# A change to a kernel

A Trainium2 kernel in raw Bass. Each change is traced through the code before it is run; then its result is given, and at the end why.

## The inputs

From the reference program:

~~~python
kernel_name = 'mk_perceiver_d1_seqx_r4_b5f116'
~~~

The reference program's inputs, by name, type and shape:

~~~text
x: float32 [2, 256, 256]
ctx_1024: float32 [2, 4096, 256]
mask_1x1xSxS2_bk0: bool [1, 1, 256, 4096]
L0_xattn_wq: float32 [256, 256]
L0_xattn_wk: float32 [256, 256]
L0_xattn_wv: float32 [256, 256]
L0_xattn_wo: float32 [256, 256]
L0_attn_Wq: float32 [256, 256]
L0_attn_bq: float32 [256]
L0_attn_Wk: float32 [256, 256]
L0_attn_bk: float32 [256]
L0_attn_Wv: float32 [256, 256]
L0_attn_bv: float32 [256]
L0_ffn_gate_w: float32 [256, 8]
L0_ffn_gate_up_w: float32 [8, 256, 1024]
L0_ffn_down_w: float32 [8, 512, 256]
~~~

## The kernel

This version passes the check below. Parts that the changes do not touch are left out, as marked.

~~~python
from contextlib import ExitStack
import concourse.bass as bass
from concourse import mybir
F32 = mybir.dt.float32
F32R = mybir.dt.float32r
BF16 = mybir.dt.bfloat16
I32 = mybir.dt.int32
U8 = mybir.dt.uint8
ALU = mybir.AluOpType
ACT = mybir.ActivationFunctionType
AX = mybir.AxisListType.X
P = 128
B, Q, E, S = 2, 256, 256, 4096
H, D = 16, 16
NH = B * H
T = B * Q // P
KIN = E // P
CK = 512
NC = S // CK
KT = S // P
UNITS = 8
UK = S // UNITS
UT = UK // P
STEPS = NH * UNITS
GROUP = 16
NE, F = 8, 512
FT = F // P
PARTS = 3
STACK = 6 * D
ROWS = STACK + PARTS
LEAD_A = 14
LEAD_B = 3
PE_UNITS = (5, 7)
DVE_UNITS = (2,)
POOL_UNITS = tuple(u for u in range(UNITS) if u not in PE_UNITS + DVE_UNITS)
MASK_SLICE = len(POOL_UNITS) * UT * Q // NC
BIG = 3.0e38
EPS = 1e-5
SLOTS = 4
LOADS = 6
def perceiver_block(nc, x, ctx_in, mask_q, mask_k, wq, wk, wv, wo, sq, bq, sk, bk, sv, bv, gate_w, up_w, down_w, out):
    k_parts = nc.dram_tensor("k_parts", (PARTS, NH, D, S), BF16, kind="Internal").ap()
    q_parts = nc.dram_tensor("q_parts", (PARTS, NH, D, Q), BF16, kind="Internal").ap()
    with ExitStack() as ctx:
        def sb(name, shape, dt=F32):
            return ctx.enter_context(nc.sbuf_tensor(name, shape, dt))
        def sem(name):
            return ctx.enter_context(nc.semaphore(name))
        V = sb("V", [P, NH, KT, D])
# ... lines 50 to 52 left out
        xnT = sb("xnT", [P, KIN, B * Q])
# ... lines 54 to 57 left out
        O = sb("O", [P, NH, Q // P, D + 1])
# ... lines 59 to 72 left out
        w_g = sb("w_g", [P, KIN, NE])
        rank = sb("rank", [P, NE])
        lg = sb("lg", [P, 8, T, NE])
        tk = sb("tk", [P, 8, T])
        wgt = sb("wgt", [P, NE, T])
        with ExitStack() as phase:
            def of_phase(name, shape, dt=F32):
                return phase.enter_context(nc.sbuf_tensor(name, shape, dt))
# ... lines 81 to 86 left out
        with ExitStack() as phase:
            def of_phase(name, shape, dt=F32):
                return phase.enter_context(nc.sbuf_tensor(name, shape, dt))
# ... lines 90 to 102 left out
        with ExitStack() as phase:
            def of_phase(name, shape, dt=F32):
                return phase.enter_context(nc.sbuf_tensor(name, shape, dt))
# ... lines 106 to 113 left out
        V_flat = V[:].rearrange("p h k d -> p (h k d)")
        half = H * KT * D
        w_raw = V_flat[:, half:half + 2 * KIN * E].rearrange("p (w a n) -> p w a n", w=2, a=KIN)
        raw_q = V_flat[:, half + 2560:half + 4608].bitcast(U8).rearrange("p (t k) -> p t k", t=Q // P)
        raw_k = V_flat[:, half + 4608:half + 6656].bitcast(U8).rearrange("p (k q) -> p k q", k=KT)
        raw_k_flat = V_flat[:, half + 4608:half + 6656].bitcast(U8)
        mask_int_flat = mask_int[:].rearrange("p u k q -> p (u k q)")
        oT = w_q
        unused = qp[:, 0]
        up_sb = V_flat[:, 0:2 * KIN * 2 * F].rearrange("p (s a n) -> p s a n", s=2, a=KIN)
        down_sb = V_flat[:, 4096:4096 + 2 * FT * E].rearrange("p (s a n) -> p s a n", s=2, a=FT)
        self_w = V_flat[:, 6144:6144 + 3 * KIN * E].rearrange("p (w a n) -> p w a n", w=3, a=KIN)
        at = half
        q2T = V_flat[:, at:at + 1024].rearrange("p (a t) -> p a t", a=KIN)
        k2T = V_flat[:, at + 1024:at + 2048].rearrange("p (a t) -> p a t", a=KIN)
        v2 = V_flat[:, at + 2048:at + 3072].rearrange("p (t e) -> p t e", t=T)
        attn = V_flat[:, at + 3072:at + 4096].rearrange("p (t e) -> p t e", t=T)
# ... lines 131 to 136 left out
        ps_a = ctx.enter_context(nc.psum_tensor("ps_a", [P, 2, 512], F32))
        ps_b = ctx.enter_context(nc.psum_tensor("ps_b", [P, 2, 1024], F32))
        ps_v = ctx.enter_context(nc.psum_tensor("ps_v", [P, 512], F32))
        ps_m = ctx.enter_context(nc.psum_tensor("ps_m", [P, 512], F32))
        BANK = [ps_a[:, 0, :], ps_a[:, 1, :], ps_b[:, 0, 0:512], ps_b[:, 0, 512:1024],
# ... lines 142 to 145 left out
        mask_q_in, mask_k_in, self_in, out_done = (sem(n) for n in ("mask_q_in", "mask_k_in", "self_in", "out_done"))
# ... lines 147 to 153 left out
        var_ready, rstd_ready, xn_ready, xnT_ps, xnT_ready = (sem(n) for n in ("var_ready", "rstd_ready", "xn_ready", "xnT_ps", "xnT_ready"))
        masks_ready = sem("masks_ready")
        k_ps, kh_ready, km_ready, v_ps = (sem(n) for n in ("k_ps", "kh_ready", "km_ready", "v_ps"))
        w_high_ready, w_split, ctx_high_ready, ctx_split = (sem(n) for n in ("w_high_ready", "w_split", "ctx_high_ready", "ctx_split"))
# ... lines 158 to 167 left out
        gate_ps, gate_sub, gate_exp = sem("gate_ps"), sem("gate_sub"), sem("gate_exp")
        xnT_high_ready, xnT_split = sem("xnT_high_ready"), sem("xnT_split")
# ... lines 170 to 172 left out
        block = ctx.enter_context(nc.Block())
        def all_chunks(eng, chunk, after_first, after_q, before_last=lambda: None):
            with eng.Fori(0, NC // 2) as i:
                for c in range(2):
                    chunk(c, i)
            after_first()
            for c in range(NC, NC + 2):
                chunk(c, 0)
            after_q()
            with eng.Fori(0, NC // 2 - 2) as i:
                for c in range(NC + 2, NC + 4):
                    chunk(c, i)
            before_last()
            for c in range(2 * NC - 2, 2 * NC):
                chunk(c, 0)
        FIRST, LAST = UNITS, STEPS - 3 * UNITS
        @block.sync
        def _(sp):
# ... lines 191 to 197 left out
            sp.dma_start(xs[:], x.rearrange("(t p) e -> p t e", p=P)).then_inc(x_in, 16)
            sp.dma_start(raw_k, mask_k.rearrange("(t p) q -> p t q", p=P)).then_inc(mask_k_in, 16)
            sp.dma_start(raw_q, mask_q.rearrange("(t p) k -> p t k", p=P)).then_inc(mask_q_in, 16)
            sp.dma_start(w_q[:], wq).then_inc(wq_in, 16)
            sp.dma_start(w_o[:], wo).then_inc(wo_in, 16)
            sp.dma_start(bias_qk[:, 0, :], bq).then_inc(small_in, 16)
            sp.dma_start(bias_qk[:, 1, :], bk).then_inc(small_in, 16)
            sp.dma_start(bias_v[:], bv.rearrange("(o e) -> o e", o=1)).then_inc(small_in, 16)
            sp.dma_start(w_g[:], gate_w.rearrange("(a p) n -> p a n", p=P)).then_inc(small_in, 16)
            def serve_chunk(c, i):
                b, j = c // NC, c % 2
                if c < 2 * NC - 2:
                    sp.wait_ge(ctx_split, i * 2 + (c + 1))
                    sp.dma_start(ctx_raw[:, j], ctx_in[i * 2 + (c + 2)]).then_inc(ctx_in_s[j], 16)
                for e in range(2):
                    sp.wait_ge(kl_ready[e], i * 2 + (c + 2))
                    rows = k_parts[:, b * H + e * 8:b * H + e * 8 + 8].rearrange("a h d k -> (h d) a k")
                    sp.dma_start(rows[:, :, bass.ds(i * (2 * CK) + (c % NC) * CK, CK)], kp[:, j, e]).then_inc(k_out[b][j], 16)
            def load_stacks(n, slot):
                sp.dma_start(kst[slot][0:48, :], k_parts[0:3, n]).then_inc(stack_in[slot], 16)
                sp.dma_start(kst[slot][48:80, :], k_parts[0:2, n]).then_inc(stack_in[slot], 16)
                sp.dma_start(kst[slot][80:96, :], k_parts[0, n]).then_inc(stack_in[slot], 16)
                sp.dma_start(qst[0:48, slot, :], q_parts[0:1, n].broadcast_to([3, D, Q])).then_inc(stack_in[slot], 16)
                sp.dma_start(qst[48:80, slot, :], q_parts[1:2, n].broadcast_to([2, D, Q])).then_inc(stack_in[slot], 16)
                sp.dma_start(qst[80:96, slot, :], q_parts[2, n]).then_inc(stack_in[slot], 16)
            def serve_q():
                for e in range(KIN):
                    sp.wait_ge(q_split, e + 1)
                    for a in range(PARTS):
                        to = q_parts[a].rearrange("(b h) d q -> (h d) b q", b=B)[e * P:(e + 1) * P]
                        sp.dma_start(to, qp[:, a, e, :].rearrange("p (b q) -> p b q", b=B)).then_inc(q_out, 16)
            def load_first():
                sp.wait_ge(q_out, 16 * PARTS * KIN)
                for j in range(2):
                    sp.wait_ge(k_out[0][j], 16 * NC + 1)
                for n in range(2):
                    load_stacks(n, n)
# ... lines 235 to 245 left out
            def load_up(e, s):
                sp.dma_start(up_sb[:, s], up_w[e]).then_inc(up_in[s], 16)
            def load_down(e, s):
                sp.dma_start(down_sb[:, s], down_w[e].rearrange("(a p) n -> p a n", p=P)).then_inc(down_in[s], 16)
# ... lines 250 to 255 left out
            with sp.Fori(0, NE // 2 - 1) as i:
                for s in range(2):
# ... lines 258 to 261 left out
                    load_down(e, s)
            sp.wait_ge(summed, NE * T + 1)
            sp.dma_start(out.rearrange("(t p) e -> p t e", p=P), xs[:]).then_inc(out_done, 16)
            sp.wait_ge(out_done, 16)
        @block.gpsimd
        def _(pool):
# ... lines 268 to 276 left out
            def rstds(n):
                pool.wait_ge(var_ready, n + 1)
                pool.tensor_tensor(rstd[:], var_eps[:], neg_half[:], ALU.pow).then_inc(rstd_ready, 1)
# ... lines 280 to 292 left out
            with pool.Fori(0, B * NC // 2) as i:
                for j in range(2):
                    for e in range(2):
                        pool.wait_ge(km_ready, i * 4 + (2 * j + e + 1))
                        pool.tensor_tensor(kp[:, j, e, 2, :], rest[:, e, :], kp[:, j, e, 1, :],
                                           ALU.subtract).then_inc(kl_ready[e], 1)
            pool.wait_ge(v_ps, 2 * B * NC)
            for e in range(2):
                pool.wait_ge(kl_ready[e], B * NC + 1)
            pool.memset(Vh[:], 0.0).then_inc(vh_set, 1)
            pool.wait_ge(vh_set, 1)
            pool.memset(Vh[:, :, :, D:D + 1], 1.0).then_inc(vh_set, 1)
            pool.wait_ge(vh_set, 2)
            pool.memset(kst_late[STACK:ROWS, :, :], 1.0).then_inc(ones_set, 1)
            pool.wait_ge(ones_set, 2)
            pool.wait_ge(masks_ready, 2 * NC + 2)
            with pool.Fori(0, NH) as n:
                for u in range(UNITS):
                    if u in POOL_UNITS:
                        pool.wait_ge(exp_done, n * UNITS + (u + 1))
                        tile = probs[:, u % 4, :]
                        keep = mask_int[:, POOL_UNITS.index(u)].rearrange("p k q -> p (k q)")
                        pool.tensor_tensor(tile.bitcast(I32), tile.bitcast(I32), keep, ALU.mult).then_inc(pool_masked, 1)
            rstds(1)
            def low_weights(base, e):
                s = e % 2
                pool.wait_ge(up_high_ready, base + (e + 1))
                pool.tensor_tensor(up_low[:, s], up_sb[:, s], up_high[:, s].bitcast(F32), ALU.subtract).then_inc(up_split, 1)
                pool.wait_ge(down_high_ready, base + (e + 1))
                pool.tensor_tensor(down_low[:, s], down_sb[:, s], down_high[:, s].bitcast(F32),
                                   ALU.subtract).then_inc(down_split, 1)
            low_weights(0, 0)
            rstds(2)
# ... lines 326 to 330 left out
        def _(act):
            act.wait_ge(consts, 1)
            act.activation(ident_bf[:], ident[:], ACT.Copy).then_inc(consts, 1)
            def high_chunk(c, i):
                j = c % 2
                act.wait_ge(ctx_in_s[j], i * 16 + 16 * (c // 2 + 1))
                act.activation(ctx_high[:, j], ctx_raw[:, j], ACT.Copy).then_inc(ctx_high_ready, 1)
            def split_k(c, i):
                b, j = c // NC, c % 2
# ... lines 340 to 343 left out
                for e in range(2):
                    act.wait_ge(k_ps, i * 4 + (2 * c + e + 1))
                    act.activation(kp[:, j, e, 0, :], BANK[e], ACT.Copy).then_inc(kh_ready, 1)
                for e in range(2):
                    act.wait_ge(k_rest, i * 4 + (2 * c + e + 2))
                    act.activation(kp[:, j, e, 1, :], rest[:, e, :], ACT.Copy).then_inc(km_ready, 1)
                if b == 0:
                    part = bass.ds(i * (2 * MASK_SLICE) + c * MASK_SLICE, MASK_SLICE)
                    act.activation(mask_int_flat[:, part], raw_k_flat[:, bass.ds(
                        i * (2 * MASK_SLICE) + (c * MASK_SLICE + len(PE_UNITS + DVE_UNITS) * UT * Q), MASK_SLICE)],
                        ACT.Copy).then_inc(masks_ready, 1)
                if c < 2 * NC - 2:
                    act.wait_ge(v_ps, i * 4 + 2 * (c + 1))
                    high_chunk(c + 2, i)
            for w, arrived in enumerate((wk_in, wv_in)):
                act.wait_ge(arrived, 16)
                act.activation(w_high[:, w], w_raw[:, w], ACT.Copy).then_inc(w_high_ready, 1)
                high_chunk(w, 0)
            act.wait_ge(mask_k_in, 16)
            def turn_x():
                for k in range(T // 2):
                    act.wait_ge(xnT_ps, 2 * (k + 1))
                    act.activation(xnT[:, :, k * 2 * P:(k + 1) * 2 * P].rearrange("p a (t q) -> p t a q", t=2),
                                   BANK[6 + k].rearrange("p (t a q) -> p t a q", t=2, a=KIN), ACT.Copy).then_inc(xnT_ready, 2)
            def high_q():
                for e in range(KIN):
                    act.wait_ge(q_ps, e + 1)
                    act.activation(qp[:, 0, e, :], BANK[6 + e], ACT.Copy, scale=float(D) ** -0.5).then_inc(q_high, 1)
            all_chunks(act, split_k, turn_x, high_q)
            def copy_xnT(n, first_bank):
                for t in range(T):
                    act.wait_ge(xnT_ps, T * n + t + 1)
                    act.activation(xnT[:, :, t * P:(t + 1) * P],
                                   BANK[first_bank + t][:, 0:E].rearrange("p (a q) -> p a q", a=KIN),
                                   ACT.Copy).then_inc(xnT_ready, 1)
            def copy_vh(n, p):
                act.activation(Vh[:, p, :, 0:D], V[:, n], ACT.Copy).then_inc(vh_ready, 1)
            def exp_unit(base, g):
                act.wait_ge(b_ps, base + g + 1)
                if g >= 4:
                    act.wait_ge(pv_done, base + (g - 3))
                act.activation(probs[:, g % 4, :], ps_b[:, g % 2, :], ACT.Exp).then_inc(exp_done, 1)
            def copy_rows(base, n):
                act.wait_ge(rows_ps, base + n + 1)
                act.activation(qst[STACK:ROWS, n % SLOTS, :], max_rows, ACT.Copy).then_inc(rows_ready, 1)
            def copy_oT(base, n):
                act.wait_ge(pv_done, base * UNITS + UNITS * (n + 1))
                if n >= 2:
                    act.wait_ge(o_ps, base + (n - 1))
                act.activation(oT[:, n % 2, :], ps_v[:, 0:Q], ACT.Copy).then_inc(oT_ready, 1)
            for b in range(2):
                act.wait_ge(v_stored[b], 2 * NC + 1)
# ... lines 396 to 402 left out
            def step(base, heads, s):
                if s % UNITS == 0 and s > 0:
                    copy_oT(heads, s // UNITS - 1)
                if s % UNITS == 4 and s // UNITS + 1 < NH:
                    copy_rows(heads, s // UNITS + 1)
                if s + LEAD_B < STEPS:
                    exp_unit(base, s + LEAD_B)
                if s % UNITS == 6 and s // UNITS + 1 < NH:
                    n = s // UNITS + 1
                    if n >= 2:
                        act.wait_ge(pv_done, base + UNITS * (n - 1))
                    copy_vh(heads + n, n % 2)
# ... lines 415 to 423 left out
            def high_up(base, e):
                s = e % 2
                act.wait_ge(up_in[s], base * 8 + 16 * (e // 2 + 1))
                if e >= 2:
                    act.wait_ge(up_ps, base * FT + FT * (e - 1))
                act.activation(up_high[:, s], up_sb[:, s], ACT.Copy).then_inc(up_high_ready, 1)
            def high_down(base, e):
                s = e % 2
                act.wait_ge(down_in[s], base * 8 + 16 * (e // 2 + 1))
                if e >= 2:
                    act.wait_ge(down_ps, base * T + T * (e - 1))
                act.activation(down_high[:, s], down_sb[:, s], ACT.Copy).then_inc(down_high_ready, 1)
            for t in range(T):
                act.wait_ge(aT_ps, t + 1)
                act.activation(aT[:, t, :], BANK[t][:, 0:E], ACT.Copy).then_inc(aT_ready, 1)
            high_up(0, 0)
            high_down(0, 0)
# ... lines 441 to 447 left out
            for t in range(T):
                act.wait_ge(s2_ready, t + 1)
                act.activation(p2[:, t, :], s2[:, t, :], ACT.Exp, bias=tk[:, 1, t:t + 1],
                               accum_out=tk[:, 2, t:t + 1]).then_inc(p2_ready, 1)
            for t in range(T):
                act.wait_ge(p2T_ps, t + 1)
                act.activation(p2T[:, t, :], BANK[t][:, 256:384], ACT.Copy).then_inc(p2T_ready, 1)
            high_up(0, 1)
            high_down(0, 1)
            copy_xnT(2, 0)
            act.wait_ge(gate_sub, 1)
            act.activation(lg[:, 1], lg[:, 0], ACT.Exp).then_inc(gate_exp, 1)
            for t in range(T):
                act.wait_ge(xnT_ready, 2 * T + t + 1)
            act.activation(xnT_high[:], xnT[:], ACT.Copy).then_inc(xnT_high_ready, 1)
            def gates(base, e):
                for f in range(FT):
                    act.wait_ge(up_ps, base * FT + (FT * e + f + 1))
                    act.activation(silu[:, f % 2, :], BANK[2 * (f % 2)], ACT.Silu).then_inc(silu_ready, 1)
                    act.wait_ge(hid_ready, base * FT + (FT * e + f + 1))
                    act.activation(hid_high[:, e % 2, f, :], hid[:, f % 2, :], ACT.Copy).then_inc(hid_high_ready, 1)
            gates(0, 0)
            with act.Fori(0, NE // 2 - 1) as i:
# ... lines 471 to 476 left out
        def _(dve):
            count = [0]
            def link(ins):
                count[0] += 1
                ins.then_inc(dve_own, 1)
                dve.wait_ge(dve_own, count[0])
            def mark(ins):
                count[0] += 1
                ins.then_inc(dve_own, 1)
            def layer_norm(n):
                for t in range(T):
                    mark(dve.bn_stats(stats[:, t, :], xs[:, t, :]))
                dve.wait_ge(dve_own, count[0])
                for t in range(T):
                    mark(dve.bn_aggr(mean_var[:, t, :], stats[:, t, :]))
                dve.wait_ge(dve_own, count[0])
                dve.tensor_scalar(var_eps[:], mean_var[:, :, 1], EPS, None, ALU.add).then_inc(var_ready, 1)
                dve.wait_ge(rstd_ready, n + 1)
                for t in range(T):
                    dve.tensor_scalar(xn[:, t, :], xs[:, t, :], mean_var[:, t, 0:1], rstd[:, t:t + 1],
                                      ALU.subtract, ALU.mult).then_inc(xn_ready, 1)
            for j in range(2):
                dve.sem_inc(v_stored[j], 1)
            dve.sem_inc(k_rest, 1)
            dve.sem_inc(summed, 1)
            def low_chunk(c, i):
                dve.wait_ge(ctx_high_ready, i * 2 + (c + 1))
                dve.tensor_tensor(ctx_low[:, c % 2], ctx_raw[:, c % 2], ctx_high[:, c % 2].bitcast(F32),
                                  ALU.subtract).then_inc(ctx_split, 1)
            def store_kv(c, i):
                b, j = c // NC, c % 2
                for e in range(2):
                    dve.wait_ge(kh_ready, i * 4 + (2 * c + e + 1))
                    dve.wait_ge(kl_ready[e], i * 2 + (c + 1))
                    dve.tensor_tensor(rest[:, e, :], BANK[e], kp[:, j, e, 0, :],
                                      ALU.subtract).then_inc(k_rest, 1)
                for v in range(2):
                    dve.wait_ge(v_ps, i * 4 + (2 * c + v + 1))
                    to = V[:, b * H:(b + 1) * H, bass.ds(i * 8 + (4 * (c % NC) + 2 * v), 2), :]
                    dve.tensor_copy(to, BANK[2 + 2 * j + v].rearrange("p (k h d) -> p h k d", k=2, h=H)
                                    ).then_inc(v_stored[j], 1)
                if c < 2 * NC - 2:
                    low_chunk(c + 2, i)
                if b == 0:
                    keys = bass.ds(i * (2 * CK) + c * CK, CK)
                    dve.tensor_scalar(mask_bias[:, :, keys], raw_q[:, :, keys], BIG, -BIG, ALU.mult,
                                      ALU.add).then_inc(masks_ready, 1)
            for w in range(2):
                dve.wait_ge(w_high_ready, w + 1)
                dve.tensor_tensor(w_low[:, w], w_raw[:, w], w_high[:, w].bitcast(F32), ALU.subtract).then_inc(w_split, 1)
                low_chunk(w, 0)
            dve.wait_ge(x_in, 16)
            layer_norm(0)
            dve.wait_ge(mask_k_in, 16)
            pe_tiles = slice(0, len(PE_UNITS) * UT)
            dve.tensor_scalar(mask_turned[:].rearrange("p u k q -> p (u k) q"), raw_k[:, pe_tiles, :], BIG, -BIG,
                              ALU.mult, ALU.add).then_inc(masks_ready, 1)
            dve_tiles = slice(len(PE_UNITS) * UT, len(PE_UNITS + DVE_UNITS) * UT)
            dve.tensor_copy(mask_keep[:].rearrange("p u k q -> p (u k) q"), raw_k[:, dve_tiles, :]).then_inc(masks_ready, 1)
            dve.wait_ge(mask_q_in, 16)
            def split_q():
                for e in range(KIN):
                    dve.wait_ge(q_high, e + 1)
                    rest_q = xn[:, 2 * e:2 * e + 2, :].rearrange("p t e -> p (t e)")
                    link(dve.scalar_tensor_tensor(rest_q, BANK[6 + e], float(D) ** -0.5, qp[:, 0, e, :],
                                                  ALU.mult, ALU.subtract))
                    link(dve.tensor_copy(qp[:, 1, e, :], rest_q))
                    dve.tensor_tensor(qp[:, 2, e, :], rest_q, qp[:, 1, e, :], ALU.subtract).then_inc(q_split, 1)
            all_chunks(dve, store_kv, lambda: dve.wait_ge(masks_ready, 2 * NC + 2), split_q)
            for n in range(NE):
                ins = dve.memset(rank[:, n:n + 1], float(NE - n))
            mark(ins)
            mark(dve.memset(ones_row[:], 1.0))
            def maxima(base, a, t):
                u, n = a % UNITS, a // UNITS
                dve.wait_ge(a_ps, base * 2 + (2 * a + t + 1))
                dve.sem_inc(tiles_seen, 1)
                dve.tensor_tensor_reduce(unused[:, t, :], ps_a[:, t, :], mask_bias[:, t, u * UK:(u + 1) * UK],
                                         1.0, -BIG, ALU.add, ALU.max,
                                         unit_max[:, n % 2, t, u:u + 1]).then_inc(a_max, 1)
            def negate_max(heads, n, part):
                p = n % 2
                if part == 0:
                    dve.wait_ge(a_max, heads * 16 + 16 * (n + 1))
                    dve.tensor_reduce(head_max[:, p, :], unit_max[:, p], AX, ALU.max).then_inc(chain, 1)
                    return
                dve.wait_ge(chain, heads * 4 + (4 * n + part))
                if part == 1:
                    dve.tensor_scalar(any_kept[:, heads + n, :], head_max[:, p, :], -1e38, None, ALU.is_gt)
                    dve.tensor_scalar(neg_parts[:, p, :, 0], head_max[:, p, :], -1.0, None, ALU.mult).then_inc(chain, 1)
                elif part == 2:
                    dve.scalar_tensor_tensor(neg_rest[:, p, :], head_max[:, p, :], -1.0, neg_parts[:, p, :, 0],
                                             ALU.mult, ALU.subtract).then_inc(chain, 1)
                elif part == 3:
                    dve.tensor_copy(neg_parts[:, p, :, 1], neg_rest[:, p, :]).then_inc(chain, 1)
                else:
                    dve.tensor_tensor(neg_parts[:, p, :, 2], neg_rest[:, p, :], neg_parts[:, p, :, 1],
                                      ALU.subtract).then_inc(neg_ready, 1)
            def mask_unit(base, g, part):
                keep = mask_keep[:, DVE_UNITS.index(g % UNITS)].rearrange("p k q -> p (k q)")
                cols = slice(part * UT * Q // 2, (part + 1) * UT * Q // 2)
                if part == 0:
                    dve.wait_ge(exp_done, base + g + 1)
                dve.scalar_tensor_tensor(probs[:, g % 4, cols], probs[:, g % 4, cols], BIG, keep[:, cols], ALU.min,
                                         ALU.mult).then_inc(dve_masked, 1)
            def store_o(heads, n):
                dve.wait_ge(o_ps, heads + n + 1)
                dve.tensor_copy(O[:, heads + n, :, :], o_cols[:, :, 0:D + 1]).then_inc(o_stored, 1)
# ... lines 585 to 590 left out
            def step(base, heads, s):
                for t in range(2):
                    if s + LEAD_A < STEPS:
                        maxima(base, s + LEAD_A, t)
                    part = 2 * (s % UNITS) + t - 3
                    if 0 <= part < 5 and s // UNITS + 1 < NH:
                        negate_max(heads, s // UNITS + 1, part)
                    g = s + 1 + t
                    if g < STEPS and g % UNITS in DVE_UNITS:
                        mask_unit(base, g, 1 - t)
                if s % UNITS == 2 and s >= UNITS:
                    store_o(heads, s // UNITS - 1)
# ... lines 603 to 614 left out
            for b in range(B):
                for t in range(2):
                    dve.tensor_tensor(attn[:, 2 * b + t, :].rearrange("p (h d) -> p h d", h=H),
                                      O[:, b * H:(b + 1) * H, t, 0:D],
                                      norm[:, b * H:(b + 1) * H, t:t + 1].broadcast_to([P, H, D]),
                                      ALU.mult).then_inc(attn_ready, 1)
            for t in range(T):
                dve.wait_ge(wo_ps, t + 1)
# ... lines 623 to 630 left out
            for t in range(T):
                dve.wait_ge(s2_ps, t + 1)
                link(dve.tensor_tensor_reduce(s2[:, t, :], BANK[4 + t][:, 0:P], group_b, 1.0, -BIG,
                                              ALU.add, ALU.max, tk[:, 0, t:t + 1]))
                dve.tensor_scalar(tk[:, 1, t:t + 1], tk[:, 0, t:t + 1], -1.0, None, ALU.mult).then_inc(s2_ready, 1)
            dve.wait_ge(p2_ready, T)
            link(dve.reciprocal(tk[:, 3, :], tk[:, 2, :]))
            for t in range(T):
                dve.wait_ge(o2_ps, t + 1)
                mark(dve.scalar_tensor_tensor(xs[:, t, :], BANK[4 + t][:, 256:512], tk[:, 3, t:t + 1], xs[:, t, :],
                                              ALU.mult, ALU.add))
            dve.wait_ge(dve_own, count[0])
            layer_norm(2)
            def wide(col):
                return col.rearrange("p (t o) -> p t o", o=1).broadcast_to([P, T, NE])
            ranks = rank[:].rearrange("p (o n) -> p o n", o=1).broadcast_to([P, T, NE])
            logits = ps_m[:, 0:T * NE].rearrange("p (t n) -> p t n", t=T)
            dve.wait_ge(gate_ps, 1)
            link(dve.tensor_reduce(tk[:, 4, :], logits, AX, ALU.max))
            dve.tensor_tensor(lg[:, 0], logits, wide(tk[:, 4, :]), ALU.subtract).then_inc(gate_sub, 1)
            dve.wait_ge(gate_exp, 1)
            link(dve.tensor_reduce(tk[:, 5, :], lg[:, 1], AX, ALU.add))
            link(dve.reciprocal(tk[:, 5, :], tk[:, 5, :]))
            link(dve.tensor_tensor(lg[:, 2], lg[:, 1], wide(tk[:, 5, :]), ALU.mult))
            def pick(values, best, chosen):
                link(dve.tensor_reduce(tk[:, best, :], values, AX, ALU.max))
                link(dve.tensor_tensor(lg[:, 3], values, wide(tk[:, best, :]), ALU.is_equal))
                link(dve.tensor_tensor(lg[:, 3], lg[:, 3], ranks, ALU.mult))
                link(dve.tensor_reduce(tk[:, 4, :], lg[:, 3], AX, ALU.max))
                link(dve.tensor_tensor(chosen, lg[:, 3], wide(tk[:, 4, :]), ALU.is_equal))
            pick(lg[:, 2], 6, lg[:, 4])
            link(dve.scalar_tensor_tensor(lg[:, 5], lg[:, 4], -2.0, lg[:, 2], ALU.mult, ALU.add))
            pick(lg[:, 5], 7, lg[:, 6])
            link(dve.tensor_tensor(tk[:, 5, :], tk[:, 6, :], tk[:, 7, :], ALU.add))
            link(dve.reciprocal(tk[:, 5, :], tk[:, 5, :]))
            link(dve.tensor_tensor(lg[:, 4], lg[:, 4], lg[:, 6], ALU.add))
            link(dve.tensor_tensor(lg[:, 4], lg[:, 4], lg[:, 2], ALU.mult))
            link(dve.tensor_tensor(wgt[:].rearrange("p n t -> p t n"), lg[:, 4], wide(tk[:, 5, :]), ALU.mult))
            def hidden(base, e):
                for f in range(FT):
                    dve.wait_ge(silu_ready, base * FT + (FT * e + f + 1))
                    dve.tensor_tensor(hid[:, f % 2, :], silu[:, f % 2, :], BANK[2 * (f % 2) + 1],
                                      ALU.mult).then_inc(hid_ready, 1)
                    dve.wait_ge(hid_high_ready, base * FT + (FT * e + f + 1))
                    dve.tensor_tensor(hid_low[:, e % 2, f, :], hid[:, f % 2, :], hid_high[:, e % 2, f, :].bitcast(F32),
                                      ALU.subtract).then_inc(hid_split, 1)
            def add_expert(base, e):
                for t in range(T):
                    dve.wait_ge(down_ps, base * T + (T * e + t + 1))
                    dve.scalar_tensor_tensor(xs[:, t, :], BANK[4 + t][:, 0:E], wgt[:, base + e, t:t + 1],
                                             xs[:, t, :], ALU.mult, ALU.add).then_inc(summed, 1)
            dve.wait_ge(xnT_high_ready, 1)
            dve.tensor_tensor(xnT_low[:], xnT[:], xnT_high[:].bitcast(F32), ALU.subtract).then_inc(xnT_split, 1)
            hidden(0, 0)
            with dve.Fori(0, NE // 2 - 1) as i:
                for j in range(2):
                    hidden(i * 2, j + 1)
                    add_expert(i * 2, j)
            hidden(0, NE - 1)
            add_expert(0, NE - 2)
            add_expert(0, NE - 1)
        @block.tensor
        def _(pe):
            def transpose_xn(n, first_bank):
                for t in range(T):
                    pe.wait_ge(xn_ready, T * n + t + 1)
                    for a in range(KIN):
                        ins = pe.transpose(BANK[first_bank + t][:, a * P:(a + 1) * P], xn[:, t, a * P:(a + 1) * P],
                                           ident[:])
                    ins.then_inc(xnT_ps, 1)
            def product(out, high, low, to_high, to_low, start, stop):
                pe.matmul(out, high, to_high, start=start, stop=False)
                pe.matmul(out, high, to_low, start=False, stop=False)
                return pe.matmul(out, low, to_high, start=False, stop=stop)
            def project_kv(c, i):
# ... lines 706 to 708 left out
                for e in range(2):
                    for a in range(KIN):
                        cols = slice(e * P, (e + 1) * P)
                        ins = product(BANK[e], w_high[:, 0, a, cols], w_low[:, 0, a, cols],
                                      ctx_high[:, j, a, :], ctx_low[:, j, a, :], a == 0, a == KIN - 1)
                    ins.then_inc(k_ps, 1)
                pe.wait_ge(v_stored[j], i * 2 + (2 * (c // 2) + 1))
                for v in range(2):
                    for k in range(2):
                        for a in range(KIN):
                            keys = slice((2 * v + k) * P, (2 * v + k + 1) * P)
                            ins = product(BANK[2 + 2 * j + v][:, k * E:(k + 1) * E],
                                          ctx_high[:, j, a, keys], ctx_low[:, j, a, keys],
                                          w_high[:, 1, a, :], w_low[:, 1, a, :], a == 0, a == KIN - 1)
                    ins.then_inc(v_ps, 1)
            def turn_x():
                for t in range(T):
                    pe.wait_ge(xn_ready, t + 1)
                    for a in range(KIN):
                        at = ((t % 2) * KIN + a) * P
                        ins = pe.transpose(BANK[6 + t // 2][:, at:at + P], xn[:, t, a * P:(a + 1) * P], ident[:])
                    ins.then_inc(xnT_ps, 1)
            def project_q():
                pe.wait_ge(wq_in, 16)
                pe.wait_ge(xnT_ready, T)
                for e in range(KIN):
                    for a in range(KIN):
                        ins = pe.matmul(BANK[6 + e], w_q[:, a, e * P:(e + 1) * P], xnT[:, a, :],
                                        start=(a == 0), stop=(a == KIN - 1))
                    ins.then_inc(q_ps, 1)
            pe.wait_ge(w_split, 2)
            pe.wait_ge(consts, 1)
            all_chunks(pe, project_kv, turn_x, project_q)
            def scores_for_max(base, a, t):
                n, u = a // UNITS, a % UNITS
                slot = n % SLOTS
                if u == 0 and t == 0:
                    pe.wait_ge(stack_in[slot], base * (16 * LOADS // (SLOTS * UNITS)) + 16 * LOADS * (n // SLOTS + 1))
                if a >= 1:
                    pe.wait_ge(a_max, base * 2 + (2 * a + t - 1))
                pe.matmul(ps_a[:, t, :], qst[0:STACK, slot, t * P:(t + 1) * P],
                          kst[slot][0:STACK, u * UK:(u + 1) * UK], start=True, stop=True).then_inc(a_ps, 1)
            def turn_max(heads, n):
                pe.wait_ge(neg_ready, heads + n + 1)
                if n >= 2:
                    pe.wait_ge(o_stored, heads + (n - 1))
                for t in range(2):
                    ins = pe.matmul(ps_m[STACK:STACK + PARTS, t * P:(t + 1) * P], neg_parts[:, n % 2, t, 0:PARTS],
                                    ident_bf[:], start=True, stop=True)
                ins.then_inc(rows_ps, 1)
# ... lines 759 to 778 left out
            def values(base, heads, g):
                n, u = g // UNITS, g % UNITS
                if u in POOL_UNITS:
                    masked = n * len(POOL_UNITS) + POOL_UNITS.index(u) + 1
                    pe.wait_ge(pool_masked, heads * len(POOL_UNITS) + masked)
                elif u in DVE_UNITS:
                    masked = n * len(DVE_UNITS) + DVE_UNITS.index(u) + 1
                    pe.wait_ge(dve_masked, heads * 2 * len(DVE_UNITS) + 2 * masked)
                else:
                    pe.wait_ge(exp_done, base + (g + 1))
# ... lines 789 to 796 left out
            def fold_o(heads, n):
                pe.wait_ge(oT_ready, heads + n + 1)
                for t in range(2):
                    ins = pe.matmul(o_cols[:, t, 0:D + 1], oT[:, n % 2, t * P:(t + 1) * P], fold[:, 0:D + 1],
                                    start=True, stop=True)
                ins.then_inc(o_ps, 1)
            pe.wait_ge(k_rest, 2 * B * NC + 1)
            for j in range(2):
                pe.wait_ge(v_stored[j], B * NC + 1)
            pe.wait_ge(masks_ready, 2 * NC + 2)
            pe.wait_ge(consts, 3)
            pe.wait_ge(ones_set, 1)
            for a in range(UNITS):
                for t in range(2):
                    scores_for_max(0, a, t)
            turn_max(0, 0)
# ... lines 813 to 853 left out
            pe.wait_ge(self_in, 48)
            pe.wait_ge(xnT_ready, 2 * T)
            for m, w in enumerate((self_w[:, 0], self_w[:, 1])):
                for e in range(KIN):
# ... lines 858 to 873 left out
                pe.wait_ge(p2_ready, t + 1)
                pe.wait_ge(v2_ready, t + 1)
                pe.transpose(BANK[t][:, 256:384], p2[:, t, :], ident[:]).then_inc(p2T_ps, 1)
            for t in range(T):
                pe.wait_ge(p2T_ready, t + 1)
                pe.matmul(BANK[4 + t][:, 256:512], p2T[:, t, :], v2[:, t, :], start=True, stop=True).then_inc(o2_ps, 1)
            transpose_xn(2, 0)
            pe.wait_ge(xnT_ready, 3 * T)
            for t in range(T):
                for a in range(KIN):
                    ins = pe.matmul(ps_m[:, t * NE:(t + 1) * NE], xnT[:, a, t * P:(t + 1) * P], w_g[:, a, :],
                                    start=(a == 0), stop=(a == KIN - 1))
            ins.then_inc(gate_ps, 1)
            def up(base, e):
                pe.wait_ge(up_split, base + (e + 1))
                for f in range(FT):
                    if e or f >= 2:
                        pe.wait_ge(hid_ready, base * FT + (FT * e + f - 1))
                    for m in range(2):
                        for a in range(KIN):
                            col = m * F + f * P
                            ins = product(BANK[2 * (f % 2) + m], up_high[:, e % 2, a, col:col + P],
                                          up_low[:, e % 2, a, col:col + P], xnT_high[:, a, :], xnT_low[:, a, :],
                                          a == 0, a == KIN - 1)
                    ins.then_inc(up_ps, 1)
            def down(base, e):
                pe.wait_ge(hid_split, base * FT + FT * (e + 1))
                pe.wait_ge(down_split, base + (e + 1))
                pe.wait_ge(summed, base * T + (T * e + 1))
                for t in range(T):
                    for f in range(FT):
                        cols = slice(t * P, (t + 1) * P)
                        ins = product(BANK[4 + t][:, 0:E], hid_high[:, e % 2, f, cols], hid_low[:, e % 2, f, cols],
                                      down_high[:, e % 2, f, :], down_low[:, e % 2, f, :], f == 0, f == FT - 1)
                    ins.then_inc(down_ps, 1)
            pe.wait_ge(xnT_split, 1)
            up(0, 0)
            pe.wait_ge(gate_sub, 1)
            with pe.Fori(0, NE // 2 - 1) as i:
                for j in range(2):
                    up(i * 2, j + 1)
                    down(i * 2, j)
            up(0, NE - 1)
            down(0, NE - 2)
            down(0, NE - 1)
def kernel(x, ctx_1024, mask_1x1xSxS2_bk0, L0_xattn_wq, L0_xattn_wk, L0_xattn_wv, L0_xattn_wo, L0_attn_Wq,
# ... lines 920 to 924 left out
    def turned(w):
        return np.asarray(w).T.reshape(KIN, P, E).transpose(1, 0, 2)
    mask = np.asarray(mask_1x1xSxS2_bk0).reshape(Q, S)
    units = mask.T.reshape(UNITS, UK, Q)
# ... lines 929 to 940 left out
    args = {name: nc.dram_tensor(name, a.shape, mybir.dt.from_np(a.dtype), kind="ExternalInput").ap()
            for name, a in arrays.items()}
    out = nc.dram_tensor("out", (B * Q, E), F32, kind="ExternalOutput").ap()
# ... lines 944 to 947 left out
~~~

## The check

Each version is built for the chip and then run in the instruction-level simulator with its race detector on. The run must end, and the outputs must be finite and agree with the reference within bounds. A version can fail by a data race, a semaphore race, a deadlock, NaN or inf, wrong values, a read of memory that it has not written, or a refusal by the build. The simulator fills memory that was never written with NaN and refuses most reads of bytes that still belong to an earlier tile.

## Change 1, to the kernel above

~~~diff
--- before.py
+++ after.py
@@ -33,7 +33,7 @@
 PE_UNITS = (5, 7)
 DVE_UNITS = (2,)
 POOL_UNITS = tuple(u for u in range(UNITS) if u not in PE_UNITS + DVE_UNITS)
-MASK_SLICE = len(POOL_UNITS) * UT * Q // NC
+PE_SLICE, DVE_SLICE, POOL_SLICE = (len(units) * UT * Q // NC for units in (PE_UNITS, DVE_UNITS, POOL_UNITS))
 BIG = 3.0e38
 EPS = 1e-5
 SLOTS = 4
@@ -117,7 +117,8 @@
         raw_q = V_flat[:, half + 2560:half + 4608].bitcast(U8).rearrange("p (t k) -> p t k", t=Q // P)
         raw_k = V_flat[:, half + 4608:half + 6656].bitcast(U8).rearrange("p (k q) -> p k q", k=KT)
         raw_k_flat = V_flat[:, half + 4608:half + 6656].bitcast(U8)
-        mask_int_flat = mask_int[:].rearrange("p u k q -> p (u k q)")
+        mask_turned_flat, mask_keep_flat, mask_int_flat = (
+            m[:].rearrange("p u k q -> p (u k q)") for m in (mask_turned, mask_keep, mask_int))
         oT = w_q
         unused = qp[:, 0]
         up_sb = V_flat[:, 0:2 * KIN * 2 * F].rearrange("p (s a n) -> p s a n", s=2, a=KIN)
@@ -305,7 +306,7 @@
             pool.wait_ge(vh_set, 2)
             pool.memset(kst_late[STACK:ROWS, :, :], 1.0).then_inc(ones_set, 1)
             pool.wait_ge(ones_set, 2)
-            pool.wait_ge(masks_ready, 2 * NC + 2)
+            pool.wait_ge(masks_ready, 4 * NC)
             with pool.Fori(0, NH) as n:
                 for u in range(UNITS):
                     if u in POOL_UNITS:
@@ -348,10 +349,11 @@
                     act.wait_ge(k_rest, i * 4 + (2 * c + e + 2))
                     act.activation(kp[:, j, e, 1, :], rest[:, e, :], ACT.Copy).then_inc(km_ready, 1)
                 if b == 0:
-                    part = bass.ds(i * (2 * MASK_SLICE) + c * MASK_SLICE, MASK_SLICE)
-                    act.activation(mask_int_flat[:, part], raw_k_flat[:, bass.ds(
-                        i * (2 * MASK_SLICE) + (c * MASK_SLICE + len(PE_UNITS + DVE_UNITS) * UT * Q), MASK_SLICE)],
-                        ACT.Copy).then_inc(masks_ready, 1)
+                    act.wait_ge(mask_k_in, 16)
+                    at = i * (2 * POOL_SLICE) + c * POOL_SLICE
+                    part = bass.ds(at, POOL_SLICE)
+                    raw = bass.ds(at + len(PE_UNITS + DVE_UNITS) * UT * Q, POOL_SLICE)
+                    act.activation(mask_int_flat[:, part], raw_k_flat[:, raw], ACT.Copy).then_inc(masks_ready, 1)
                 if c < 2 * NC - 2:
                     act.wait_ge(v_ps, i * 4 + 2 * (c + 1))
                     high_chunk(c + 2, i)
@@ -359,7 +361,6 @@
                 act.wait_ge(arrived, 16)
                 act.activation(w_high[:, w], w_raw[:, w], ACT.Copy).then_inc(w_high_ready, 1)
                 high_chunk(w, 0)
-            act.wait_ge(mask_k_in, 16)
             def turn_x():
                 for k in range(T // 2):
                     act.wait_ge(xnT_ps, 2 * (k + 1))
@@ -454,12 +455,13 @@
                 act.activation(p2T[:, t, :], BANK[t][:, 256:384], ACT.Copy).then_inc(p2T_ready, 1)
             high_up(0, 1)
             high_down(0, 1)
-            copy_xnT(2, 0)
+            for t in range(T):
+                act.wait_ge(xnT_ps, 2 * T + t + 1)
+                turned_xn = BANK[4 + t][:, 0:E].rearrange("p (a q) -> p a q", a=KIN)
+                act.activation(xnT_high[:, :, t * P:(t + 1) * P], turned_xn, ACT.Copy).then_inc(xnT_high_ready, 1)
+                act.activation(xnT[:, :, t * P:(t + 1) * P], turned_xn, ACT.Copy).then_inc(xnT_ready, 1)
             act.wait_ge(gate_sub, 1)
             act.activation(lg[:, 1], lg[:, 0], ACT.Exp).then_inc(gate_exp, 1)
-            for t in range(T):
-                act.wait_ge(xnT_ready, 2 * T + t + 1)
-            act.activation(xnT_high[:], xnT[:], ACT.Copy).then_inc(xnT_high_ready, 1)
             def gates(base, e):
                 for f in range(FT):
                     act.wait_ge(up_ps, base * FT + (FT * e + f + 1))
@@ -518,6 +520,15 @@
                 if c < 2 * NC - 2:
                     low_chunk(c + 2, i)
                 if b == 0:
+                    dve.wait_ge(mask_k_in, 16)
+                    part = bass.ds(i * (2 * PE_SLICE) + c * PE_SLICE, PE_SLICE)
+                    dve.tensor_scalar(mask_turned_flat[:, part], raw_k_flat[:, part], BIG, -BIG, ALU.mult,
+                                      ALU.add).then_inc(masks_ready, 1)
+                    at = i * (2 * DVE_SLICE) + c * DVE_SLICE
+                    part = bass.ds(at, DVE_SLICE)
+                    raw = bass.ds(at + len(PE_UNITS) * UT * Q, DVE_SLICE)
+                    dve.tensor_copy(mask_keep_flat[:, part], raw_k_flat[:, raw]).then_inc(masks_ready, 1)
+                    dve.wait_ge(mask_q_in, 16)
                     keys = bass.ds(i * (2 * CK) + c * CK, CK)
                     dve.tensor_scalar(mask_bias[:, :, keys], raw_q[:, :, keys], BIG, -BIG, ALU.mult,
                                       ALU.add).then_inc(masks_ready, 1)
@@ -527,13 +538,6 @@
                 low_chunk(w, 0)
             dve.wait_ge(x_in, 16)
             layer_norm(0)
-            dve.wait_ge(mask_k_in, 16)
-            pe_tiles = slice(0, len(PE_UNITS) * UT)
-            dve.tensor_scalar(mask_turned[:].rearrange("p u k q -> p (u k) q"), raw_k[:, pe_tiles, :], BIG, -BIG,
-                              ALU.mult, ALU.add).then_inc(masks_ready, 1)
-            dve_tiles = slice(len(PE_UNITS) * UT, len(PE_UNITS + DVE_UNITS) * UT)
-            dve.tensor_copy(mask_keep[:].rearrange("p u k q -> p (u k) q"), raw_k[:, dve_tiles, :]).then_inc(masks_ready, 1)
-            dve.wait_ge(mask_q_in, 16)
             def split_q():
                 for e in range(KIN):
                     dve.wait_ge(q_high, e + 1)
@@ -542,7 +546,7 @@
                                                   ALU.mult, ALU.subtract))
                     link(dve.tensor_copy(qp[:, 1, e, :], rest_q))
                     dve.tensor_tensor(qp[:, 2, e, :], rest_q, qp[:, 1, e, :], ALU.subtract).then_inc(q_split, 1)
-            all_chunks(dve, store_kv, lambda: dve.wait_ge(masks_ready, 2 * NC + 2), split_q)
+            all_chunks(dve, store_kv, lambda: dve.wait_ge(masks_ready, 4 * NC), split_q)
             for n in range(NE):
                 ins = dve.memset(rank[:, n:n + 1], float(NE - n))
             mark(ins)
@@ -641,32 +645,39 @@
                                               ALU.mult, ALU.add))
             dve.wait_ge(dve_own, count[0])
             layer_norm(2)
+            for t in range(T):
+                dve.wait_ge(xnT_high_ready, t + 1)
+                at = slice(t * P, (t + 1) * P)
+                dve.tensor_tensor(xnT_low[:, :, at], BANK[4 + t][:, 0:E].rearrange("p (a q) -> p a q", a=KIN),
+                                  xnT_high[:, :, at].bitcast(F32), ALU.subtract).then_inc(xnT_split, 1)
             def wide(col):
                 return col.rearrange("p (t o) -> p t o", o=1).broadcast_to([P, T, NE])
             ranks = rank[:].rearrange("p (o n) -> p o n", o=1).broadcast_to([P, T, NE])
-            logits = ps_m[:, 0:T * NE].rearrange("p (t n) -> p t n", t=T)
+            logits = BANK[3][:, 0:T * NE].rearrange("p (t n) -> p t n", t=T)
             dve.wait_ge(gate_ps, 1)
             link(dve.tensor_reduce(tk[:, 4, :], logits, AX, ALU.max))
             dve.tensor_tensor(lg[:, 0], logits, wide(tk[:, 4, :]), ALU.subtract).then_inc(gate_sub, 1)
-            dve.wait_ge(gate_exp, 1)
-            link(dve.tensor_reduce(tk[:, 5, :], lg[:, 1], AX, ALU.add))
-            link(dve.reciprocal(tk[:, 5, :], tk[:, 5, :]))
-            link(dve.tensor_tensor(lg[:, 2], lg[:, 1], wide(tk[:, 5, :]), ALU.mult))
+            def softmax():
+                dve.wait_ge(gate_exp, 1)
+                link(dve.tensor_reduce(tk[:, 5, :], lg[:, 1], AX, ALU.add))
+                link(dve.reciprocal(tk[:, 5, :], tk[:, 5, :]))
+                link(dve.tensor_tensor(lg[:, 2], lg[:, 1], wide(tk[:, 5, :]), ALU.mult))
             def pick(values, best, chosen):
                 link(dve.tensor_reduce(tk[:, best, :], values, AX, ALU.max))
                 link(dve.tensor_tensor(lg[:, 3], values, wide(tk[:, best, :]), ALU.is_equal))
                 link(dve.tensor_tensor(lg[:, 3], lg[:, 3], ranks, ALU.mult))
                 link(dve.tensor_reduce(tk[:, 4, :], lg[:, 3], AX, ALU.max))
                 link(dve.tensor_tensor(chosen, lg[:, 3], wide(tk[:, 4, :]), ALU.is_equal))
-            pick(lg[:, 2], 6, lg[:, 4])
-            link(dve.scalar_tensor_tensor(lg[:, 5], lg[:, 4], -2.0, lg[:, 2], ALU.mult, ALU.add))
-            pick(lg[:, 5], 7, lg[:, 6])
-            link(dve.tensor_tensor(tk[:, 5, :], tk[:, 6, :], tk[:, 7, :], ALU.add))
-            link(dve.reciprocal(tk[:, 5, :], tk[:, 5, :]))
-            link(dve.tensor_tensor(lg[:, 4], lg[:, 4], lg[:, 6], ALU.add))
-            link(dve.tensor_tensor(lg[:, 4], lg[:, 4], lg[:, 2], ALU.mult))
-            link(dve.tensor_tensor(wgt[:].rearrange("p n t -> p t n"), lg[:, 4], wide(tk[:, 5, :]), ALU.mult))
-            def hidden(base, e):
+            def pick_first():
+                pick(lg[:, 2], 6, lg[:, 4])
+                link(dve.scalar_tensor_tensor(lg[:, 5], lg[:, 4], -2.0, lg[:, 2], ALU.mult, ALU.add))
+            def expert_weights():
+                link(dve.tensor_tensor(tk[:, 5, :], tk[:, 6, :], tk[:, 7, :], ALU.add))
+                link(dve.reciprocal(tk[:, 5, :], tk[:, 5, :]))
+                link(dve.tensor_tensor(lg[:, 4], lg[:, 4], lg[:, 6], ALU.add))
+                link(dve.tensor_tensor(lg[:, 4], lg[:, 4], lg[:, 2], ALU.mult))
+                link(dve.tensor_tensor(wgt[:].rearrange("p n t -> p t n"), lg[:, 4], wide(tk[:, 5, :]), ALU.mult))
+            def hidden(base, e, beside=()):
                 for f in range(FT):
                     dve.wait_ge(silu_ready, base * FT + (FT * e + f + 1))
                     dve.tensor_tensor(hid[:, f % 2, :], silu[:, f % 2, :], BANK[2 * (f % 2) + 1],
@@ -674,14 +685,14 @@
                     dve.wait_ge(hid_high_ready, base * FT + (FT * e + f + 1))
                     dve.tensor_tensor(hid_low[:, e % 2, f, :], hid[:, f % 2, :], hid_high[:, e % 2, f, :].bitcast(F32),
                                       ALU.subtract).then_inc(hid_split, 1)
+                    if beside:
+                        beside[f]()
             def add_expert(base, e):
                 for t in range(T):
                     dve.wait_ge(down_ps, base * T + (T * e + t + 1))
                     dve.scalar_tensor_tensor(xs[:, t, :], BANK[4 + t][:, 0:E], wgt[:, base + e, t:t + 1],
                                              xs[:, t, :], ALU.mult, ALU.add).then_inc(summed, 1)
-            dve.wait_ge(xnT_high_ready, 1)
-            dve.tensor_tensor(xnT_low[:], xnT[:], xnT_high[:].bitcast(F32), ALU.subtract).then_inc(xnT_split, 1)
-            hidden(0, 0)
+            hidden(0, 0, (softmax, pick_first, lambda: pick(lg[:, 5], 7, lg[:, 6]), expert_weights))
             with dve.Fori(0, NE // 2 - 1) as i:
                 for j in range(2):
                     hidden(i * 2, j + 1)
@@ -712,6 +723,7 @@
                         ins = product(BANK[e], w_high[:, 0, a, cols], w_low[:, 0, a, cols],
                                       ctx_high[:, j, a, :], ctx_low[:, j, a, :], a == 0, a == KIN - 1)
                     ins.then_inc(k_ps, 1)
+                pe.wait_ge(w_split, 2)
                 pe.wait_ge(v_stored[j], i * 2 + (2 * (c // 2) + 1))
                 for v in range(2):
                     for k in range(2):
@@ -736,7 +748,7 @@
                         ins = pe.matmul(BANK[6 + e], w_q[:, a, e * P:(e + 1) * P], xnT[:, a, :],
                                         start=(a == 0), stop=(a == KIN - 1))
                     ins.then_inc(q_ps, 1)
-            pe.wait_ge(w_split, 2)
+            pe.wait_ge(w_split, 1)
             pe.wait_ge(consts, 1)
             all_chunks(pe, project_kv, turn_x, project_q)
             def scores_for_max(base, a, t):
@@ -803,7 +815,7 @@
             pe.wait_ge(k_rest, 2 * B * NC + 1)
             for j in range(2):
                 pe.wait_ge(v_stored[j], B * NC + 1)
-            pe.wait_ge(masks_ready, 2 * NC + 2)
+            pe.wait_ge(masks_ready, 4 * NC)
             pe.wait_ge(consts, 3)
             pe.wait_ge(ones_set, 1)
             for a in range(UNITS):
@@ -877,11 +889,11 @@
             for t in range(T):
                 pe.wait_ge(p2T_ready, t + 1)
                 pe.matmul(BANK[4 + t][:, 256:512], p2T[:, t, :], v2[:, t, :], start=True, stop=True).then_inc(o2_ps, 1)
-            transpose_xn(2, 0)
+            transpose_xn(2, 4)
             pe.wait_ge(xnT_ready, 3 * T)
             for t in range(T):
                 for a in range(KIN):
-                    ins = pe.matmul(ps_m[:, t * NE:(t + 1) * NE], xnT[:, a, t * P:(t + 1) * P], w_g[:, a, :],
+                    ins = pe.matmul(BANK[3][:, t * NE:(t + 1) * NE], xnT[:, a, t * P:(t + 1) * P], w_g[:, a, :],
                                     start=(a == 0), stop=(a == KIN - 1))
             ins.then_inc(gate_ps, 1)
             def up(base, e):
@@ -906,7 +918,7 @@
                         ins = product(BANK[4 + t][:, 0:E], hid_high[:, e % 2, f, cols], hid_low[:, e % 2, f, cols],
                                       down_high[:, e % 2, f, :], down_low[:, e % 2, f, :], f == 0, f == FT - 1)
                     ins.then_inc(down_ps, 1)
-            pe.wait_ge(xnT_split, 1)
+            pe.wait_ge(xnT_split, T)
             up(0, 0)
             pe.wait_ge(gate_sub, 1)
             with pe.Fori(0, NE // 2 - 1) as i:
~~~

### Trace

1. The hunks, in order.
   - Constants: `PE_SLICE, DVE_SLICE, POOL_SLICE` replace `MASK_SLICE`.
   - Flat views of `mask_turned` and `mask_keep` are added.
   - Pool waits for `masks_ready` at `4 * NC`.
   - ACT `split_k`: `mask_k_in` is awaited inside the chunk, and the wait before the loop is removed.
   - ACT, third transposed x: banks 4 to 7 are copied to `xnT_high`, then to `xnT`.
   - DVE `store_kv`: mask slices per chunk; the whole-mask block is removed.
   - DVE: `xnT_low` is computed from PSUM before the gate; `logits` moves from `ps_m` to `BANK[3]`; the gate chain is cut up into `hidden(0, 0, ...)`.
   - PE: `w_split` is awaited as 1 and then 2; `masks_ready` at `4 * NC`; `transpose_xn(2, 4)`; gate product into `BANK[3]`; `xnT_split` at `T`.

2. Slices. UT·Q = 4·256 = 1024 and NC = 8. PE_SLICE = 2·1024/8 = 256, DVE_SLICE = 128, POOL_SLICE = 640.
   - Trip i=0, c=0 takes mask_turned 0..255. Trip i=1, c=1 takes 768..1023. The last, i=3, c=1, takes 1792..2047, the end of two units.
   - For mask_keep the last slice is 896..1023, read from raw 2048+896 on.
   - For mask_int the last slice is 4480..5119, read from raw 3072+4480 on, ending at 8192 bytes = 2048 F32 words. That is the length of `raw_k`, so every slice stays in bounds.

3. Count of `masks_ready`. Each b=0 chunk gives one from ACT and three from DVE, so 8·4 = 32 = `4 * NC`. The old total 2·NC+2 = 18 was two whole-mask ops plus two per chunk. All three waiters ask for the full total, so no subset of increments can meet them.

4. Could V of b=1 overwrite raw masks still to be read? V of heads 16 to 31 is the second half of V, where `raw_k` lies. DVE stores it only from chunk 8 on, after `lambda: dve.wait_ge(masks_ready, 4 * NC)`. That covers ACT's reads and DVE's own. The arrival waits `mask_k_in` and `mask_q_in` stand before each moved read.

5. `w_split`. DVE writes `w_low[:, 0]` and increments to 1, then `w_low[:, 1]` and increments to 2. The K products read index 0 only, after 1. The V products read index 1, after `pe.wait_ge(w_split, 2)` in the chunk. ACT and DVE reach w=1 without needing PE, so there is no cycle. The opening ctx waits of `project_kv` are left out.

6. `transpose_xn(2, 4)` writes columns 0..255 of banks 4 to 7. Earlier contents there include s2 in columns 0..127 and o2 in 256..511, both read by DVE. DVE waits `dve_own` after the o2 reads and only then runs `layer_norm(2)`, whose `xn_ready` PE needs at 2T+t+1 = 9..12. These writes are ordered after those reads.

7. ACT and DVE on one bank: for each t, ACT copies `BANK[4 + t]` to `xnT_high`, increments `xnT_high_ready`, and then reads the same bank again for `xnT`. DVE waits for `xnT_high_ready` t+1 and reads `BANK[4 + t]` as well. Does anything keep the second ACT read apart from DVE's read? Nothing does: `xnT_ready` is not awaited by DVE here. The Trainium skill's PSUM page says that two engines on one bank and quadrant collide, reads against reads included. On the chip this is a fault. Whether the detector counts two reads is not settled by the printed code, so this remains possible rather than certain.

8. The moved logits. PE writes `BANK[3][:, t * NE:(t + 1) * NE]`, columns 0..31, and increments `gate_ps`. DVE, after `dve.wait_ge(gate_ps, 1)`, reads those columns twice: `tensor_reduce(tk[:, 4, :], logits, ...)` and the subtract that increments `gate_sub`. Who writes `BANK[3]` next?
   - After the gate, PE runs `pe.wait_ge(xnT_split, T)`, then `up(0, 0)`, then `pe.wait_ge(gate_sub, 1)`.
   - In `up`, the output is `BANK[2 * (f % 2) + m]`. For f=0 that is banks 0 and 1; for f=1, banks 2 and 3. So f=1, m=1 writes all 512 columns of `BANK[3]`.
   - The wait inside is `if e or f >= 2`. At e=0, f=1 it is not taken.

9. Could another semaphore imply the order?
   - `xnT_split` reaches T=4 from DVE's four subtracts, which stand before the logits reads in DVE's stream, so it says nothing about them.
   - `up_split` ≥ 1 comes from Pool's `low_weights(0, 0)`, which depends on weights alone.
   - `hid_ready` is first awaited at f=2, after the write in question.
   - `gate_sub` is awaited after the whole of `up(0, 0)`.
   No path runs from DVE's reads to PE's f=1 writes. In the old code logits lay in `ps_m`, which `up` never touches, and the `gate_sub` wait preceded the `down` that could reuse it. The move carries the buffer into the range of `up` and leaves the wait behind.

10. Timing: f=0 issues 2·2·3 = 12 products with 512 columns before m=0 of f=1, so DVE's two short reads will probably finish first and the values be right. That is an observation about duration, not an ordering. A detector that looks for an ordering edge reports it regardless.

11. The rest of the gate chain. `hidden(0, 0, beside)` runs four callbacks for f=0..3. `softmax` waits for `gate_exp`, which ACT issues before `gates(0, 0)` and which needs only `gate_sub`, so there is no cycle. Each op is linked through `dve_own`, and `expert_weights` ends before `add_expert` reads `wgt`. `xnT_high` and `xnT_low` are complete when `xnT_split` is 4, because each subtract follows its own `xnT_high_ready`.

12. Weighing. The mask slices, counts, weight split and gate callbacks close. What remains is the unordered write of `BANK[3]` by `up(0, 0)` at f=1 against DVE's logits reads, present on every schedule, and ahead of it in time the possible read-read collision of banks 4 to 7. Both are the same kind of failure. The forecast is a data race in PSUM, with a small chance that the detector goes by actual overlap and passes it.

Verdict before the run: it fails with a data race (chance of passing: 8 in 100).

### Result

The version failed with a data race.

~~~text
PsumBankConflict: PSUM bank conflict (core 0): DVE READ(ps_b) and the earlier Activation READ(ps_b) both use PSUM bank 4, partitions 0-31, and nothing orders them: the earlier instruction is Activation instruction #473 and engine DVE is only synchronized with Activation instructions through #472.
Prior Instruction I-1146 : ACT Activation out=[dt.float32@xnT_set:[[1024, 128], [512, 2], [1, 128]]] in=[dt.float32@ps_b_set+1024:[[2048, 128], [1, 256]], 0, 1, 0] func=ActivationFunctionType.Copy  update:S[xnT_ready]++1
Current Instruction I-2207 : DVE TensorTensor wait:S[xnT_high_ready]>=1 out=[dt.float32r@xnT_low_set:[[1024, 128], [512, 2], [1, 128]]] in=[dt.float32@ps_b_set+1024:[[2048, 128], [1, 256]], dt.float32@xnT_high_set:[[1024, 128], [512, 2], [1, 128]]] op=AluOpType.subtract  update:S[xnT_split]++1
~~~

## Trying a fix

Step 7 found it: Activation instruction #473, I-1146, is the second read of bank 4, marked by `xnT_ready`; DVE's I-2207 waits only for `xnT_high_ready` at 1, so through #472. DVE needs `xnT_ready` too. Steps 8 and 9 give the `BANK[3]` fault, cured by an earlier `gate_sub` wait.

~~~diff
--- before.py
+++ after.py
@@ -648,4 +648,5 @@
             for t in range(T):
                 dve.wait_ge(xnT_high_ready, t + 1)
+                dve.wait_ge(xnT_ready, 2 * T + t + 1)
                 at = slice(t * P, (t + 1) * P)
                 dve.tensor_tensor(xnT_low[:, :, at], BANK[4 + t][:, 0:E].rearrange("p (a q) -> p a q", a=KIN),
@@ -920,6 +921,6 @@
                     ins.then_inc(down_ps, 1)
             pe.wait_ge(xnT_split, T)
+            pe.wait_ge(gate_sub, 1)
             up(0, 0)
-            pe.wait_ge(gate_sub, 1)
             with pe.Fori(0, NE // 2 - 1) as i:
                 for j in range(2):
~~~

The third round brings `xnT_ready` to 9 through 12, so `2 * T + t + 1` covers both ACT reads of each bank. ACT's copies need only PE's transposes, and `gate_sub` needs only the gate product and DVE, so neither wait closes a cycle. PE then writes `BANK[3]` after both logits reads. The remaining risk is a left-out buffer placement under the earlier writes of `xnT_high` and `xnT_low`, or another fault in the gate chain that was hidden. Chance of passing: 87 in 100.

The patched version passed the check.

The run confirms that the patched version passes in the simulator; it was not run on a chip. The DVE wait cures the reported fault. Moving the `gate_sub` wait also orders `BANK[3]`, but no run tested that hunk alone. It holds back more than needed: products for f=0 in `up(0, 0)` write banks 0 and 1, so the wait could stand at f=1. Their overlap with the logits reads is given up.

## Why change 1 failed

The deciding rule comes from the Trainium skill's PSUM page and from the message: two engines on one bank and quadrant conflict, reads against reads included. By that page a run on the chip goes wrong if the two overlap: `PSUM_COLLISION`, with wrong data for the readers. Before the change, ACT read each bank once, and DVE formed `xnT_low` from `xnT` in SBUF.

The trace in hindsight. Step 7 found the reported pair exactly, but step 12 rested the forecast chiefly on `BANK[3]`. Step 7 left open only whether the detector counts two reads, and step 12 carried that doubt into "the possible read-read collision". The result settles it: the detector does count them, and reports the pair because nothing orders it.

The `BANK[3]` fault of steps 8 to 10 follows from the code, but the failing run stopped earlier and never reported it. The patched version orders that pair as well, so its pass does not show what the detector would have said of it.

To carry over. When a change makes a second engine read a PSUM bank, check that each of its reads is ordered, before or after, against every access by the first engine to that bank and quadrant. A wait for the producer of its other operand does not cover a read that the first engine makes after that producer.
